# A change to a kernel

A Trainium2 kernel in raw Bass for eight cores. Each change is traced through the code before it is run; then its result is given, and at the end why.

## The inputs

From the reference program:

~~~python
kernel_name = 'mk_vit_tower_d4_tok_img256_r4_aff801'
~~~

The reference program's inputs, by name, type and shape, before any split over the cores:

~~~text
x: float32 [8, 64, 128, 64]
L0_tok_W: float32 [64, 1152]
L0_attn_Wq: float32 [64, 64]
L0_attn_bq: float32 [64]
L0_attn_Wk: float32 [64, 64]
L0_attn_bk: float32 [64]
L0_attn_Wv: float32 [64, 64]
L0_attn_bv: float32 [64]
L0_attn_Wo: float32 [64, 64]
L0_attn_bo: float32 [64]
L0_attn_shift_logits: float32 [4, 4]
L0_attn_alibi_slope: float32 [4]
L0_ffn_router_w: float32 [8, 64]
L0_ffn_w1: float32 [8, 64, 64]
L0_ffn_b1: float32 [8, 64]
L0_ffn_w2: float32 [8, 64, 64]
L0_ffn_b2: float32 [8, 64]
L1_attn_Wq: float32 [64, 64]
L1_attn_Wk: float32 [64, 64]
L1_attn_Wv: float32 [64, 64]
L1_attn_Wm: float32 [64, 64]
L1_attn_W1: float32 [128, 128]
L1_attn_W2: float32 [128, 64]
L1_attn_g1: float32 [64]
L1_attn_b1: float32 [64]
L1_attn_g2: float32 [64]
L1_attn_b2: float32 [64]
L1_ffn_Wg: float32 [8, 64]
L1_ffn_bg: float32 [8]
L1_ffn_W1: float32 [8, 256, 64]
L1_ffn_b1: float32 [8, 256]
L1_ffn_W2: float32 [8, 64, 256]
L1_ffn_b2: float32 [8, 64]
L2_attn_Wq: float32 [64, 64]
L2_attn_Wk: float32 [64, 64]
L2_ffn_Wg: float32 [64, 8]
L2_ffn_bg: float32 [8]
L2_ffn_W1: float32 [8, 64, 256]
L2_ffn_b1: float32 [8, 256]
L2_ffn_W2: float32 [8, 256, 64]
L2_ffn_b2: float32 [8, 64]
L3_attn_Wk: float32 [64, 64]
L3_attn_Wv: float32 [64, 64]
L3_attn_Wr: float32 [64, 64]
L3_attn_Wo: float32 [64, 64]
L3_attn_Wk_ffn: float32 [64, 256]
L3_attn_Wv_ffn: float32 [256, 64]
L3_attn_Wr_ffn: float32 [64, 64]
L3_attn_g1: float32 [64]
L3_attn_b1: float32 [64]
L3_attn_g2: float32 [64]
L3_attn_b2: float32 [64]
L3_attn_spatial_decay: float32 [64]
L3_attn_spatial_first: float32 [64]
L3_ffn_W1: float32 [64, 256]
L3_ffn_b1: float32 [256]
L3_ffn_Wg: float32 [256, 8]
L3_ffn_bg: float32 [8]
L3_ffn_Wd: float32 [8, 256, 64]
L3_ffn_bd: float32 [8, 64]
~~~

## The kernel

This version passes the check below. Parts that the changes do not touch are left out, as marked.

~~~python
import numpy as np
import concourse.bass as bass
from concourse import mybir
from contextlib import ExitStack
F32 = mybir.dt.float32
U32 = mybir.dt.uint32
FR = mybir.dt.float32r
ALU = mybir.AluOpType
ACT = mybir.ActivationFunctionType
AX = mybir.AxisListType.X
B = 1
CORES = 8
C = 64
T_IN = 128
V = 64
PATCH, STRIDE = 16, 8
NP = T_IN // STRIDE
L = V * NP
TT = L // 128
HALF = L // 2
NF = PATCH // 2 + 1
E = 8
HID = 256
EPS = 1e-5
H0, DH0 = 4, 16
SHIFTS = (0, 4, 8, 12)
SMAX = SHIFTS[-1]
WINDOW = 64
QB = 32
NQ = L // QB
KW = QB + WINDOW
SW = KW + SMAX
LP = SMAX + L + WINDOW
MASKED = -30000.0
H1, D1 = 8, 8
ATT_EPS = 1e-6
IMAGES = {
    "tok": [("wk", 8 * C), ("dft", 128)],
# ... lines 39 to 53 stand in the diff
    for name, n in IMAGES[image]:
        out[name] = (at, n)
        at += n
    return out, at
class Memory:
    def __init__(self, nc, ctx):
        self.nc, self.ctx = nc, ctx
        self.stored = nc.alloc_semaphore("stored")
        self.loaded = {n: nc.alloc_semaphore(f"loaded_{n}") for n in (*IMAGES, "ident", "iota")}
        self.split, self.scaled, self.n_split = nc.alloc_semaphore("split"), nc.alloc_semaphore("scaled"), 0
        self.h = self.sb("h", [128, B, TT, C])
        self.ident = self.sb("ident", [128, 128])
        self.halves = self.sb("halves", [128, TT])
        self.eps = self.sb("eps", [128, TT])
        self.carrier = self.sb("carrier", [128, 1])
        self.iota = self.sb("iota", [128, TT, E])
        self.xn = self.sb("xn", [128, TT, C])
        self.xc = self.sb("xc", [128, TT, C])
        self.bs = self.sb("bs", [128, TT, 6])
        self.mv = self.sb("mv", [128, TT, 2])
        self.ve = self.sb("ve", [128, TT])
        self.rs = self.sb("rs", [128, TT])
        self.images = {n: self.sb(f"img_{n}", [128, columns(n)[1]]) for n in IMAGES}
# ... lines 77 to 82 stand in the diff
        return self.ctx.enter_context(self.nc.sbuf_tensor(name, shape, dt))
def per_tile(stat, width=C):
    return stat.unsqueeze(2).to_broadcast([128, stat.shape[1], width])
def of_parity(t, r):
    return t[:, r::2]
def layernorm_vector(nc, dve, mem, m, sems):
    normalise(nc, dve, mem, lambda r: of_parity(mem.h[:, 0], r), lambda r: of_parity(mem.xn, r), m, sems)
def normalise(nc, dve, mem, source, out, m, sems, wait_source=None):
    steps = sems["ln_steps"]
    for r in range(2):
        if wait_source:
# ... lines 94 to 96 left out
        ins.then_inc(steps, 1)
        dve.wait_ge(steps, 4 * m + 2 * r + 1)
# ... lines 99 to 102 left out
        nc.vector.tensor_tensor(of_parity(mem.xc, r), source(r), per_tile(of_parity(mem.mv, r)[:, :, 0]),
                                ALU.subtract).then_inc(steps, 1)
    for r in range(2):
        dve.wait_ge(steps, 4 * m + 2 * r + 2)
# ... lines 107 to 120 left out
def open_sems(nc, ctx, stage, names):
    sems = {n: nc.alloc_semaphore(f"{stage}_{n}") for n in names}
# ... lines 123 to 129 left out
def stage_tok(nc, mem, x, images):
    with ExitStack() as ctx:
        sb = lambda n, s: ctx.enter_context(nc.sbuf_tensor(n, s, F32))
# ... lines 133 to 138 left out
        S = open_sems(nc, ctx, "tok", ("x_even", "x_odd", "edge", "zeroed", "fold_psum", "folded", "next_ready",
                                       "tokens_psum", "tokens_ready", "turned"))
        w = weights_of(mem, "tok")
        wk = w("wk").rearrange("p (g c) -> p g c", c=C)
        fold, out, turned = mem.pairs[0], mem.bank[2], mem.bank[3]
# ... lines 144 to 154 left out
        def _(sp):
# ... lines 156 to 160 left out
            sp.dma_start(mem.ident[:], images["ident"]).then_inc(mem.loaded["ident"], 16)
# ... lines 162 to 175 left out
        def _(dve):
# ... lines 177 to 186 left out
            dve.wait_ge(S["turned"], 1)
            nc.vector.tensor_copy(mem.h[:, 0].rearrange("p t c -> p (t c)"), turned)
        @block.scalar
        def _(act):
# ... lines 191 to 198 left out
            nc.scalar.activation(nxt[0:C, NP // 2 - 1], edge_x[:].unsqueeze(1).to_broadcast([C, STRIDE // 2, V]),
                                 ACT.Copy).then_inc(S["next_ready"], 1)
# ... lines 201 to 206 left out
        def _(pe):
# ... lines 208 to 221 left out
            pe.wait_ge(mem.loaded["ident"], 16)
            for k in range(4):
                pe.wait_ge(S["tokens_ready"], k // 2 + 1)
                last = nc.tensor.transpose(turned[:, 128 * k:128 * k + 128], tokens[:, 128 * k:128 * k + 128],
                                           mem.ident[:])
            last.then_inc(S["turned"], 1)
SPLIT = {"attn0": ("wq", "wk"), "moe0": ("w1", "wr"), "attn1": ("wq", "wkv"), "moe1": ("w1", "wr"), "attn2": ("wqk",),
         "moe2": ("w1", "wr"), "attn3": (), "moe3": ("w1",)}
NEXT = dict(zip(("attn0", "moe0", "attn1", "moe1", "attn2", "moe2", "attn3"),
                ("moe0", "attn1", "moe1", "attn2", "moe2", "attn3", "moe3")))
def split_ahead(nc, pool, mem, stage):
# ... lines 233 to 238 stand in the diff
        pool.wait_ge(mem.scaled, 1)
    for n, name in enumerate(SPLIT[stage]):
        hi, lo = mem.pair_of[stage, name]
        nc.gpsimd.tensor_copy(hi[:], image_part(mem, stage, name)).then_inc(mem.split, 1)
        mem.n_split += 1
        pool.wait_ge(mem.split, mem.n_split)
        nc.gpsimd.tensor_tensor(lo[:], image_part(mem, stage, name), hi[:].bitcast(F32), ALU.subtract)
def image_part(mem, stage, name, rows=slice(0, 128)):
    at, n = columns(stage)[0][name]
# ... lines 248 to 264 stand in the diff
        dif = sb("dif", [128, TT])
        ex = sb("ex", [128, TT, E])
# ... lines 267 to 281 stand in the diff
            if residual:
                pool.wait_ge(S["xn_ready"], 2)
                nc.gpsimd.tensor_tensor(mem.h[:, 0, :, :], mem.h[:, 0, :, :], mem.xn[:], ALU.add
                                        ).then_inc(S["h_plus_xn"], 1)
            if stage in NEXT:
                split_ahead(nc, pool, mem, NEXT[stage])
        def gate(dve):
            k = [0]
            def step(ins):
                k[0] += 1
                ins.then_inc(S["gate"], 1)
            def own():
                dve.wait_ge(S["gate"], k[0])
# ... lines 295 to 299 left out
                step(nc.vector.tensor_tensor(lg[:], scores, w("br").unsqueeze(1).to_broadcast([128, TT, E]), ALU.add))
# ... lines 301 to 308 left out
                ins = nc.vector.max_index(i8[:, t, :], m8[:, t, :], lg[:, t, :])
            step(ins)
            own()
            if top2:
                nc.vector.tensor_tensor(dif[:], m8[:, :, 0], m8[:, :, 1], ALU.subtract).then_inc(S["picked"], 1)
                for n in range(2):
                    step(nc.vector.tensor_tensor(hot[:, n], mem.iota[:], per_tile(i8[:, :, n], E), ALU.is_equal))
                dve.wait_ge(S["exp_ready"], 1)
                step(nc.vector.tensor_scalar(wtop[:, 0], ex[:, :, 0], 0.5, 0.5, ALU.mult, ALU.add))
                step(nc.vector.tensor_scalar(wtop[:, 1], ex[:, :, 0], -0.5, 0.5, ALU.mult, ALU.add))
                own()
# ... lines 320 to 326 stand in the diff
                dve.wait_ge(S["exp_ready"], 1)
                step(nc.vector.tensor_reduce(dif[:], ex[:], AX, ALU.add))
# ... lines 329 to 474 stand in the diff
        for k in range(TT // 2):
            out, tok = banks[r][0:C, 128 * k:128 * k + 128], tokens[:, 2 * k + r, :]
            if k == r == 0:
                last = nc.tensor.matmul(out, tok, mem.ident[:], start=True, stop=True)
            else:
                last = nc.tensor.transpose(out, tok, mem.ident[:])
        last.then_inc(S["turned"], 1)
def in_tiles(xt, rows, r):
    return xt[rows, 512 * r:512 * r + 512]
def in_tokens(xt, rows, r):
# ... lines 485 to 487 left out
def spread_scalar(nc, act, S, banks, xt, order):
    for r in range(2):
        act.wait_ge(S["turned"], r + 1)
        src = banks[r][0:C, :] if order is in_tiles else bank_mv(banks[r][0:C, :])
        nc.scalar.activation(order(xt, slice(0, C), r), src, ACT.Copy).then_inc(S["xh_ready"], 1)
def spread_vector(nc, dve, S, banks, xt, order):
    for r in range(2):
        dve.wait_ge(S["xh_ready"], r + 1)
        src = banks[r][0:C, :] if order is in_tiles else bank_mv(banks[r][0:C, :])
        nc.vector.tensor_tensor(order(xt, slice(C, 128), r), src, order(xt, slice(0, C), r).bitcast(F32),
                                ALU.subtract).then_inc(S["xl_ready"], 1)
XT_SEMS = ("turned", "xh_ready", "xl_ready")
def stage_attn2(nc, mem, stage):
    with ExitStack() as ctx:
        sb = lambda n, s, d=F32: ctx.enter_context(nc.sbuf_tensor(f"{stage}_{n}", s, d))
        xt = sb("xt", [128, L], FR)
# ... lines 504 to 507 left out
        total = sb("total", [128, TT])
# ... lines 509 to 511 left out
        S = open_sems(nc, ctx, stage, LN_SEMS + XT_SEMS + (
            "projected", "high_ready", "low_ready", "scored", "topped", "exped", "p_turned", "pt_ready", "mixed",
            "recip", "added"))
        TQ = mem.bank[0:2]
        SC = mem.pairs[1:3]
        PT = mem.bank[6:8]
# ... lines 518 to 525 left out
        def _(dve):
            layernorm_vector(nc, dve, mem, 0, S)
            spread_vector(nc, dve, S, TQ, xt, in_tiles)
            for n in range(4):
                half = n % 2
                dve.wait_ge(S["high_ready"], n + 1)
                if n < 2:
                    ins = nc.vector.tensor_tensor(qs[C:128, cols(half)], TQ[half][C:128, :],
                                                  qs[C:128, cols(half)].bitcast(F32), ALU.subtract)
                else:
                    ins = nc.vector.tensor_tensor(kl[:, cols(half)], PT[half], kh[:, cols(half)].bitcast(F32), ALU.subtract)
                ins.then_inc(S["low_ready"], 1)
            def maximum(u):
                dve.wait_ge(S["scored"], u + 1)
                nc.vector.tensor_reduce(top[:, u:u + 1], SC[u % 2][:], AX, ALU.max, negate=True).then_inc(S["topped"], 1)
            def copy_pt(u):
                dve.wait_ge(S["p_turned"], 2 * u + 2)
                nc.vector.tensor_copy(pt[:, u % 2, cols(1)], PT[1]).then_inc(S["pt_ready"], 1)
                nc.vector.reciprocal(inverse[:, u:u + 1], total[:, u:u + 1]).then_inc(S["recip"], 1)
# ... lines 545 to 557 left out
        def _(act):
            spread_scalar(nc, act, S, TQ, xt, in_tiles)
            for n in range(4):
                half = n % 2
                act.wait_ge(S["projected"], n + 1)
                to, bank = (qs, TQ[half]) if n < 2 else (kh, PT[half])
                nc.scalar.activation(to[:, cols(half)], bank, ACT.Copy).then_inc(S["high_ready"], 1)
            def exponentials(u):
# ... lines 566 to 568 left out
                nc.scalar.activation(p[:, u % 2, :], SC[u % 2][:], ACT.Exp, bias=top[:, u:u + 1],
                                     accum_out=total[:, u:u + 1]).then_inc(S["exped"], 1)
            def copy_pt(u):
                act.wait_ge(S["p_turned"], 2 * u + 1)
                nc.scalar.activation(pt[:, u % 2, cols(0)], PT[0], ACT.Copy).then_inc(S["pt_ready"], 1)
# ... lines 574 to 579 left out
        def _(pe):
            turn_tensor(nc, pe, mem.xn, mem, S, TQ)
            pe.wait_ge(S["xl_ready"], 2)
            for n in range(4):
                half, wc = n % 2, slice(128 * (n // 2), 128 * (n // 2) + 128)
                out = (TQ if n < 2 else PT)[half]
                nc.tensor.matmul(out, wh[:, wc], xt[:, cols(half)], start=True, stop=False)
                nc.tensor.matmul(out, wl[:, wc], xt[:, cols(half)], start=False, stop=True).then_inc(S["projected"], 1)
            pe.wait_ge(S["low_ready"], 4)
            def score(u):
                if u >= 2:
                    pe.wait_ge(S["exped"], u - 1)
                at = 512 * (u % 2) + 128 * (u // 2)
                for half in range(2):
                    out = SC[u % 2][:, cols(half)]
                    nc.tensor.matmul(out, qs[:, at:at + 128], kh[:, cols(half)], start=True, stop=False)
                    last = nc.tensor.matmul(out, qs[:, at:at + 128], kl[:, cols(half)], start=False, stop=True)
                last.then_inc(S["scored"], 1)
            def turn(u):
# ... lines 599 to 601 left out
                for half in range(2):
                    for c in range(4):
                        at = 512 * half + 128 * c
# ... lines 605 to 623 left out
def stage_attn1(nc, mem, stage):
    with ExitStack() as ctx:
        sb = lambda n, s, d=F32: ctx.enter_context(nc.sbuf_tensor(f"{stage}_{n}", s, d))
        w = weights_of(mem, stage)
        xt = sb("xt", [128, L], FR)
# ... lines 629 to 637 left out
        catt, hidden = sb("catt", [128, L]), sb("hidden", [128, L])
        mn = sb("mn", [128, TT, C])
        S = open_sems(nc, ctx, stage, LN_SEMS + XT_SEMS + (
            "ones", "q_psum", "q_parts", "q_feat", "kv_psum", "k_parts", "k_feat", "v_ready", "kv_sum", "kvm_ready",
            "num_psum", "den_ready", "den_inverse", "num_ready", "msg_turned", "msgt_ready", "merged", "cat_turned",
            "catt_ready", "up", "hidden_ready", "down", "scaled", "h_plus_xn", "h_plus_bias", "kept"))
        T = mem.bank[0:2]
# ... lines 645 to 656 left out
        def _(pool):
# ... lines 658 to 660 left out
            nc.gpsimd.tensor_tensor(mem.h[:, 0], mem.h[:, 0], cat[:, :, 0:C], ALU.add).then_inc(S["h_plus_xn"], 1)
            pool.wait_ge(S["h_plus_xn"], 1)
            nc.gpsimd.tensor_tensor(mem.h[:, 0], mem.h[:, 0], w("b2").unsqueeze(1).to_broadcast([128, TT, C]), ALU.add
                                    ).then_inc(S["h_plus_bias"], 1)
# ... lines 665 to 668 left out
        def _(dve):
# ... lines 670 to 684 left out
            for r in range(2):
# ... lines 686 to 691 left out
                for k in range(TT // 2):
                    ins = nc.vector.tensor_tensor(
# ... lines 694 to 701 left out
            dve.wait_ge(S["h_plus_bias"], 1)
            for r in range(2):
                part, h = of_parity(mn, r), of_parity(mem.h[:, 0], r)
# ... lines 705 to 707 left out
            for r in range(2):
                part, h = of_parity(mn, r), of_parity(mem.h[:, 0], r)
                dve.wait_ge(S["scaled"], r + 1)
                nc.vector.tensor_tensor(h, h, part, ALU.add).then_inc(S["kept"], 1)
        @block.scalar
        def _(act):
            spread_scalar(nc, act, S, T, xt, in_tiles)
            for r in range(2):
# ... lines 716 to 718 left out
                nc.scalar.activation(kr[:, r], kv[:, :, 0:C], ACT.Relu).then_inc(S["k_parts"], 1)
                act.wait_ge(S["ones"], 1)
                nc.scalar.activation(vs[:, r, :, 0:C], kv[:, :, C:2 * C], ACT.Copy).then_inc(S["v_ready"], 1)
            for r in range(2):
                act.wait_ge(S["q_psum"], r + 1)
                nc.scalar.activation(qe[:, cols(r)], Q[r][0:C, :], ACT.Exp)
                nc.scalar.activation(qr[:, cols(r)], Q[r][0:C, :], ACT.Relu).then_inc(S["q_parts"], 1)
            for r in range(2):
                act.wait_ge(S["msg_turned"], r + 1)
                nc.scalar.activation(msgt[:, cols(r)], T[r][0:C, :], ACT.Copy).then_inc(S["msgt_ready"], 1)
# ... lines 729 to 737 left out
            def tile(r, k):
                return slice(512 * r + 128 * k, 512 * r + 128 * k + 128)
# ... lines 740 to 786 left out
                nc.tensor.matmul(Q[r], w("w1"), catt[:, cols(r)], start=True, stop=True).then_inc(S["up"], 1)
# ... lines 788 to 790 left out
                    last = nc.tensor.matmul(MO[r][:, C * k:C * k + C], hidden[:, tile(r, k)], w("w2"),
                                            start=True, stop=True)
                last.then_inc(S["down"], 1)
class Attn0:
    def __init__(self, mem, ctx):
        sb = lambda n, s, d=F32: ctx.enter_context(mem.nc.sbuf_tensor(f"attn0_{n}", s, d))
# ... lines 797 to 803 left out
        self.bias = sb("bias", [128, SW])
        self.bias_pair = sb("bias_high", [128, SW], FR), sb("bias_low", [128, SW], FR)
        self.ident = sb("ident", [128, 128], FR)
# ... lines 807 to 810 left out
        self.zeroed, self.steps, self.exped = (mem.nc.alloc_semaphore(f"early_{n}") for n in ("zeroed", "steps", "setup_exp"))
def attn0_zero(nc, pool, mem):
    own = mem.attn0
# ... lines 814 to 823 left out
    for n, (part, block_at) in enumerate(((64, NQ - 2), (32, NQ - 1), (64, NQ - 1))):
# ... lines 825 to 827 left out
def attn0_setup_vector(nc, dve, mem):
    own = mem.attn0
    w = lambda name: image_part(mem, "attn0", name)
    steps, setup = own.steps, own.setup
# ... lines 832 to 856 left out
    own = mem.attn0
# ... lines 858 to 862 left out
def stage_attn0(nc, mem, stage):
    with ExitStack() as ctx:
        sb = lambda n, s, d=F32: ctx.enter_context(nc.sbuf_tensor(f"{stage}_{n}", s, d))
        w = weights_of(mem, stage)
        xt = sb("xt", [128, L], FR)
        (wqh, wql), (wkh, wkl) = mem.pair_of[stage, "wq"], mem.pair_of[stage, "wk"]
        own = mem.attn0
# ... lines 870 to 877 left out
        S = open_sems(nc, ctx, stage, LN_SEMS + XT_SEMS + (
            "xp_ready", "near_ready", "far_ready", "xs_ready", "qk_psum", "q_ready",
            "k_ready", "v_psum", "v_ready", "scored", "topped", "exped", "mixing", "mixed", "in_window", "p_turned",
            "pt_ready", "valued", "rec_ready", "cn_ready", "cn_masked", "ctx_psum", "ctx_ready", "out_psum", "added"))
        TB = mem.bank[0:2]
        SB = mem.bank[2:4]
        PB = mem.bank[4:6]
        CB = mem.bank[6:8]
# ... lines 886 to 901 left out
                nc.gpsimd.tensor_tensor(p[:, n % 2], p[:, n % 2], w("keep").unsqueeze(1).to_broadcast([128, 4, KW]),
                                        ALU.mult).then_inc(S["in_window"], 1)
# ... lines 904 to 913 left out
        def _(dve):
            layernorm_vector(nc, dve, mem, 0, S)
            spread_vector(nc, dve, S, TB, xt, in_tokens)
            total = xs[:, 0:L]
# ... lines 918 to 938 left out
            def mix(n, k):
                src = e[:, n % 2, :, SMAX - SHIFTS[k]:SMAX - SHIFTS[k] + KW]
# ... lines 941 to 945 left out
                else:
                    dve.wait_ge(S["mixing"], 3 * n + k)
                    ins = nc.vector.scalar_tensor_tensor(p[:, n % 2], src, ws[:, k:k + 1], p[:, n % 2], ALU.mult, ALU.add)
# ... lines 949 to 971 left out
        def _(act):
# ... lines 973 to 989 left out
            def exponentials(n):
# ... lines 991 to 993 left out
                for k in range(4):
                    nc.scalar.activation(e[:, n % 2, k, :], SB[n % 2][:, SW * k:SW * k + SW], ACT.Exp,
                                         bias=top[:, n % 2, k:k + 1]).then_inc(S["exped"], 1)
# ... lines 997 to 1001 left out
            def divided(n):
# ... lines 1003 to 1005 left out
                for k in range(4):
                    ins = nc.scalar.activation(cn[:, n % 2, k, :], sums(n)[:, k, 0:C], ACT.Copy,
                                               scale=rec[:, n % 2, k:k + 1])
# ... lines 1009 to 1028 left out
        def _(pe):
# ... lines 1030 to 1041 left out
            def score(n):
                if n >= 2:
                    pe.wait_ge(S["exped"], 4 * (n - 1))
                for part in own.bias_pair:
                    nc.tensor.matmul(SB[n % 2][:, 0:4 * SW], own.ident[:],
                                     part[:].unsqueeze(1).to_broadcast([128, 4, SW]), start=(part is own.bias_pair[0]),
                                     stop=False)
                for k in range(4):
                    b = 4 * n + k
                    last = nc.tensor.matmul(SB[n % 2][:, SW * k:SW * k + SW],
                                            qd[:, b].rearrange("p h q -> p (h q)"), kt[:, QB * b:QB * b + SW],
                                            start=False, stop=(k == 3))
                last.then_inc(S["scored"], 1)
# ... lines 1055 to 1070 left out
            def gather(n):
                pe.wait_ge(S["cn_masked"], n + 1)
                for k in range(4):
                    at = 128 * (n % 4) + QB * k
                    last = nc.tensor.matmul(TB[n // 4][0:C, at:at + QB], cn[:, n % 2, k, :], w("selq"),
                                            start=True, stop=True)
                last.then_inc(S["ctx_psum"], 1)
# ... lines 1078 to 1098 left out
            for u in range(TT):
                at = 512 * (u % 2) + 128 * (u // 2)
                last = nc.tensor.matmul(SB[0][:, C * u:C * u + C], ctx_t[:, at:at + 128], w("wo", slice(0, C + 1)),
                                        start=True, stop=True)
            last.then_inc(S["out_psum"], 1)
def stage_attn3(nc, mem, stage):
    first_half, second_half = slice(0, C), slice(C, 128)
    with ExitStack() as ctx:
        sb = lambda n, s: ctx.enter_context(nc.sbuf_tensor(f"{stage}_{n}", s, F32))
# ... lines 1108 to 1117 left out
        relu, kk = sb("relu", [128, 4, HALF]), sb("kk", [128, 2, L])
        th, gated = sb("th", [128, TT, C]), sb("gated", [128, TT, C])
        S = open_sems(nc, ctx, stage, LN_SEMS + (
            "consts", "x0_var", "x0_rstd", "x0_ready", "turned", "ht_ready", "kvr", "wkv", "logs", "exps", "sr_ready",
            "sy_ready", "x1_psum", "x1_ready", "turned2", "h2_ready", "up", "relu_ready", "kk_ready", "gate_psum",
            "th_ready", "down", "h_plus_x1", "gated", "kept"))
# ... lines 1124 to 1153 left out
        def _(dve):
# ... lines 1155 to 1158 left out
            nc.vector.tensor_scalar(wu[:, 1:2], w("first"), 1.0 / L, None, ALU.mult).then_inc(S["consts"], 1)
            dve.wait_ge(S["consts"], 1)
            nc.vector.tensor_copy(wrow[:], wu[:, 0:1].to_broadcast([128, HALF])).then_inc(S["consts"], 1)
            normalise(nc, dve, mem, lambda r: of_parity(mem.h[:, 0], r), lambda r: of_parity(z, r), 0, S)
            dve.wait_ge(S["turned"], 2)
            for half in range(2):
                nc.vector.tensor_scalar(in_halves(ht, half, 1), bank_half(ZT[1], half, first_half), w("g1")[first_half],
                                        w("b1")[first_half], ALU.mult, ALU.add).then_inc(S["ht_ready"], 1)
            dve.wait_ge(S["x0_rstd"], 1)
            nc.vector.tensor_tensor(x0[:], mem.xc[:], per_tile(rs0[:]), ALU.mult).then_inc(S["x0_ready"], 1)
            done = [0]
            def step(ins):
                done[0] += 1
                ins.then_inc(S["wkv"], 1)
                return done[0]
# ... lines 1174 to 1190 left out
            nc.vector.tensor_tensor(e2[:], K, o[:, after], ALU.subtract).then_inc(S["logs"], 1)
            n = step(nc.vector.scalar_tensor_tensor(top[:], K, wu[:, 1:2], o[:, before], ALU.add, ALU.max))
            dve.wait_ge(S["wkv"], n)
            nc.vector.tensor_tensor(a1[:], o[:, before], top[:], ALU.subtract).then_inc(S["logs"], 1)
            nc.vector.scalar_tensor_tensor(e1[:], K, wu[:, 1:2], top[:], ALU.add, ALU.subtract).then_inc(S["logs"], 1)
# ... lines 1196 to 1225 left out
            for r in range(2):
                for half in range(2):
                    ins = nc.vector.scalar_tensor_tensor(
# ... lines 1229 to 1245 left out
            for r in range(2):
# ... lines 1247 to 1252 left out
                nc.vector.scalar_tensor_tensor(h, of_parity(gated, r), 0.5, h, ALU.mult, ALU.add).then_inc(S["kept"], 1)
        @block.scalar
        def _(act):
            act.wait_ge(S["turned"], 1)
            for half in range(2):
                nc.scalar.activation(in_halves(ht, half, 0), bank_half(ZT[0], half, first_half), ACT.Identity,
                                     bias=w("b1")[first_half], scale=w("g1")[first_half]).then_inc(S["ht_ready"], 1)
            for n, log in enumerate((a2, e2, a1, e1)):
                act.wait_ge(S["logs"], n + 1)
                nc.scalar.activation(log[:], log[:], ACT.Exp).then_inc(S["exps"], 1)
            act.wait_ge(S["kvr"], 3)
            nc.scalar.activation(sr[:], R, ACT.Tanh, scale=0.5).then_inc(S["sr_ready"], 1)
# ... lines 1265 to 1267 left out
            for n in range(4):
                act.wait_ge(S["up"], n + 1)
                nc.scalar.activation(relu[:, n], UP[n], ACT.Relu).then_inc(S["relu_ready"], 1)
            act.wait_ge(S["gate_psum"], 1)
            nc.scalar.activation(th[:], by_tile(GATE), ACT.Tanh, scale=0.5).then_inc(S["th_ready"], 1)
        @block.tensor
        def _(pe):
            def at(u):
# ... lines 1276 to 1278 left out
            for r in range(2):
# ... lines 1280 to 1282 left out
                last.then_inc(S["turned"], 1)
            pe.wait_ge(S["ht_ready"], 4)
            for bank, name in ((K, "wk"), (VALUE, "wv"), (R, "wr")):
                nc.tensor.matmul(bank, w(name), ht[:], start=True, stop=True).then_inc(S["kvr"], 1)
# ... lines 1287 to 1326 left out
        mem = Memory(nc, ctx)
# ... lines 1328 to 1334 left out
STAGES = ("attn0", "moe0", "attn1", "moe1", "attn2", "moe2", "attn3", "moe3")
def weight_images(a):
    img = {n: np.zeros((128, columns(n)[1]), np.float32) for n in IMAGES}
    def put(image, name, value, r0=0, c0=0):
        at, n = columns(image)[0][name]
        value = np.asarray(value)
        img[image][r0:r0 + value.shape[0], at + c0:at + c0 + value.shape[1]] = value
    def both(image, name, value, c0=0):
        put(image, name, value, 0, c0)
        put(image, name, value, 64, c0)
# ... lines 1345 to 1352 stand in the diff
    parts = a["L0_tok_W"].reshape(C, 2, NF, C)
    parts = np.concatenate([parts[:, 0], parts[:, 1, 1:NF - 1]], 1)
    put("tok", "wk", parts.reshape(8, 128, C).transpose(1, 0, 2).reshape(128, 8 * C))
    both("moe0", "w1", a["L0_ffn_w1"].transpose(1, 0, 2).reshape(C, E * C))
    for e in range(E):
        put("moe0", "w2", a["L0_ffn_w2"][e], 64 * (e % 2), 128 * (e // 2) + 64 * (e % 2))
# ... lines 1359 to 1364 stand in the diff
            ("moe1", w1, w2, a["L1_ffn_Wg"].T, a["L1_ffn_b1"], a["L1_ffn_b2"], a["L1_ffn_bg"]),
            ("moe2", a["L2_ffn_W1"].transpose(1, 0, 2).reshape(C, E * HID),
             a["L2_ffn_W2"].reshape(16, 128, C).transpose(1, 0, 2).reshape(128, 16 * C),
             a["L2_ffn_Wg"], a["L2_ffn_b1"], a["L2_ffn_b2"], a["L2_ffn_bg"])):
        both(name, "w1", w1)
        put(name, "w2", w2)
        both(name, "wr", wr)
        put(name, "b1", b1.reshape(16, 128).T)
        biases(name, b2)
        every(name, "br", br)
# ... lines 1375 to 1404 left out
    def spread(m):
        out = np.zeros((128, m.shape[1]), np.float32)
        for h in range(H0):
            out[32 * h:32 * h + DH0] = m[DH0 * h:DH0 * h + DH0]
        return out
# ... lines 1410 to 1450 left out
~~~

## The check

Each version is built for the chip and then run in the instruction-level simulator with its race detector on. The run must end, and the outputs must be finite and agree with the reference within bounds. A version can fail by a data race, a semaphore race, a deadlock, NaN or inf, wrong values, a read of memory that it has not written, or a refusal by the build. The simulator fills memory that was never written with NaN and refuses most reads of bytes that still belong to an earlier tile. The race detector takes semaphore waits and drains, with what follows from them, as order. Queue order serves between TensorE's matmuls and transposes, except in the row-tile case below; on another engine it does not order a compute instruction's write after an earlier compute instruction's read, whatever the distance. It also counts as data races, when nothing orders them, two engines on one PSUM bank and 32-partition quadrant, reads included; two matmuls from different row tiles of one tiling mode into one bank and quadrant; and two Pool instructions in which different Q7 cores both read or both write the same 16 partitions, the cores being counted from each operand's start partition. A wait on an engine's compute instruction covers its earlier compute instructions. Most reads of SBUF or PSUM bytes last written under another tensor's name are refused, padding included.

## Change 1, to the kernel above

~~~diff
--- before.py
+++ after.py
@@ -39,15 +39,15 @@
     "attn0": [("wq", 128), ("wk", 128), ("wv", C), ("wo", C), ("bq", 1), ("bk", 1), ("slope", 1), ("shift", 4),
               ("svals", 4), ("dist", SW), ("pen", SW), ("headmask", C), ("selq", QB), ("keep", KW),
               ("right", WINDOW)],
-    "moe0": [("w1", E * C), ("w2", 4 * 128), ("wr", E), ("b1", 4), ("b2", E * C)],
+    "moe0": [("w1", E * C), ("w2", 4 * 128), ("wr", E), ("b1", 4), ("b2", 4), ("pick", 4 * 128), ("fold", C)],
     "attn1": [("wq", C), ("wkv", 2 * C), ("wm", C), ("w1", 128), ("w2", C), ("g1", 1), ("b1", 1),
               ("g2", C), ("b2", C), ("head", C)],
-    "moe1": [("w1", E * HID), ("w2", 16 * C), ("wr", E), ("b1", 16), ("b2", E * C), ("br", E)],
+    "moe1": [("w1", E * HID), ("w2", 16 * C), ("wr", E), ("b1", 16), ("b2", 4), ("br", E)],
     "attn2": [("wqk", 256)],
-    "moe2": [("w1", E * HID), ("w2", 16 * C), ("wr", E), ("b1", 16), ("b2", E * C), ("br", E)],
+    "moe2": [("w1", E * HID), ("w2", 16 * C), ("wr", E), ("b1", 16), ("b2", 4), ("br", E)],
     "attn3": [("wk", 128), ("wv", 128), ("wr", 128), ("wo", C), ("wkf", HID), ("wvf", 2 * C), ("wrf", C),
               ("g1", 1), ("b1", 1), ("g2", 1), ("b2", 1), ("decay", 1), ("first", 1)],
-    "moe3": [("w1", HID), ("b1", 2), ("wr", 2 * E), ("w2", 2 * E * C), ("b2", E * C), ("br", E)],
+    "moe3": [("w1", HID), ("b1", 2), ("wr", 2 * E), ("w2", 2 * E * C), ("b2", 4), ("br", E)],
 }
 def columns(image):
     at, out = 0, {}
@@ -77,6 +77,7 @@
         self.pair_of = {(stage, name): tuple(self.sb(f"{stage}_{name}_{part}", [128, columns(stage)[0][name][1]], FR)
                                              for part in ("high", "low"))
                         for stage in SPLIT for name in SPLIT[stage]}
+        self.pick = self.sb("pick", [2 * E, 4 * 128], FR)
         self.pairs = [ctx.enter_context(nc.psum_tensor(f"banks{k}", [128, 1024], F32)) for k in range(4)]
         self.bank = [self.pairs[k // 2][:, 512 * (k % 2):512 * (k % 2) + 512] for k in range(8)]
     def sb(self, name, shape, dt=F32):
@@ -233,6 +234,7 @@
     pool.wait_ge(mem.loaded[stage], 16)
     if stage == "moe0":
         pool.wait_ge(mem.loaded["iota"], 16)
+        nc.gpsimd.tensor_copy(mem.pick[:], image_part(mem, stage, "pick", slice(0, 2 * E)))
     if stage == "attn2":
         wq = image_part(mem, stage, "wqk")[:, 0:128]
         nc.gpsimd.tensor_scalar(wq, wq, C ** -0.5, None, ALU.mult).then_inc(mem.scaled, 1)
@@ -248,17 +250,20 @@
     return mem.images[stage][rows, at:at + n]
 def stage_moe(nc, mem, stage):
     shared, top2, residual, relu = stage == "moe3", stage != "moe3", stage == "moe0", stage == "moe1"
-    per_half = {"moe0": 4, "moe1": 8, "moe2": 8, "moe3": 1}[stage]
-    group = {"moe0": 1, "moe1": 2, "moe2": 2, "moe3": 2}[stage]
-    chunks, steps, ring = per_half * group, 2 * per_half, 4
+    wide = stage in ("moe1", "moe2")
+    per_pair = {"moe0": 1, "moe1": 4, "moe2": 4, "moe3": 0}[stage]
+    PAIRS = E // 2
+    STEPS = 2 * PAIRS
+    n_hid = 4 if shared else STEPS * per_pair
+    ring = {"moe0": 8, "moe1": 8, "moe2": 8, "moe3": 4}[stage]
     with ExitStack() as ctx:
         sb = lambda n, s, d=F32: ctx.enter_context(nc.sbuf_tensor(f"{stage}_{n}", s, d))
         w = weights_of(mem, stage)
-        b1, wr, w2, b2d = w("b1"), w("wr"), w("w2"), w("b2", slice(0, TT * E))
+        b1, wr, w2, b2 = w("b1"), w("wr"), w("w2"), w("b2")
         xt = sb("xt", [128, L], FR)
         w1h, w1l = mem.pair_of[stage, "w1"]
         wrh, wrl = mem.pair_of.get((stage, "wr"), (None, None))
-        hid = sb("hid", [128, ring, group, HALF])
+        hid = sb("hid", [128, ring, HALF])
         lg = sb("lg", [128, TT, E])
         m8 = sb("m8", [128, TT, 8])
         i8 = sb("i8", [128, TT, 8], U32)
@@ -267,15 +272,24 @@
         wtop = sb("wtop", [128, 2, TT])
         hot = sb("hot", [128, 2, TT, E])
         cw = sb("cw", [128, TT, E])
-        cwt = sb("cwt", [TT * E, 128])
-        prod = sb("prod", [128, TT // 2, 512])
-        res = sb("res", [128, TT, C])
+        cw_pair = sb("cw_pair", [128, TT, 2, E], FR)
+        cwt = sb("cwt", [2 * E, L], FR)
+        cwb = sb("cwb", [128, STEPS, HALF])
+        wy = sb("wy", [128, 2, PAIRS, HALF])
         S = open_sems(nc, ctx, stage, LN_SEMS + XT_SEMS + (
             "scored", "gate", "picked", "exp_ready", "weights_ready", "hidden", "hid_ready", "experts",
-            "y_used", "summed", "cwt_psum", "cwt_ready", "bias_psum", "h_plus_xn", "h_plus_bias", "kept"))
-        Y, HB, SC, BB = mem.bank[0:4], mem.bank[4:6], mem.bank[6], mem.bank[7]
-        TB = (SC, BB)
+            "weighed", "summed", "cwt_psum", "cwt_ready", "spread_psum", "spread_ready", "out_psum", "h_plus_xn", "kept"))
+        Y, CB, HB, SC = mem.bank[0:3], mem.bank[3], mem.bank[4:6], mem.bank[6]
+        TB = mem.bank[6:8]
+        CT = OUT = (mem.bank[7], mem.bank[6])
         block = ctx.enter_context(nc.Block())
+        def chunk_of(n):
+            if shared:
+                return n % 2
+            if not wide:
+                return n % PAIRS
+            p, part, e = n // 4 % PAIRS, n // 2 % 2, n % 2
+            return 4 * p + 2 * e + part
         @block.gpsimd
         def _(pool):
             layernorm_pool(nc, pool, mem, 0, S)
@@ -320,7 +334,7 @@
                 for n in range(2):
                     step(nc.vector.tensor_tensor(hot[:, n], hot[:, n], per_tile(wtop[:, n], E), ALU.mult))
                 own()
-                nc.vector.tensor_tensor(cw[:], hot[:, 0], hot[:, 1], ALU.add).then_inc(S["weights_ready"], 1)
+                step(nc.vector.tensor_tensor(cw[:], hot[:, 0], hot[:, 1], ALU.add))
             else:
                 nc.vector.tensor_tensor(lg[:], lg[:], per_tile(m8[:, :, 0], E), ALU.subtract).then_inc(S["picked"], 1)
                 step(nc.vector.tensor_tensor(hot[:, 0], mem.iota[:], per_tile(i8[:, :, 0], E), ALU.is_equal))
@@ -329,146 +343,207 @@
                 own()
                 step(nc.vector.reciprocal(wtop[:, 0], dif[:]))
                 own()
-                nc.vector.tensor_tensor(cw[:], hot[:, 0], per_tile(wtop[:, 0], E), ALU.mult
-                                        ).then_inc(S["weights_ready"], 1)
-            dve.wait_ge(S["weights_ready"], 1)
-        def combine(dve, g):
-            def weigh(n):
-                dve.wait_ge(S["experts"], TT // 2 * ((g + 1) * per_half - 1) + n + 1)
-                if g:
-                    dve.wait_ge(S["summed"], n + 1)
-                nc.vector.tensor_tensor(prod[:, n, :].rearrange("p (e d) -> p e d", d=C),
-                                        Y[n].rearrange("p (e d) -> p e d", d=C),
-                                        cw[:, 2 * n + g, :].unsqueeze(2).to_broadcast([128, E, C]), ALU.mult
-                                        ).then_inc(S["y_used"], 1)
-            def total(n):
-                dve.wait_ge(S["y_used"], 4 * g + n + 1)
-                nc.vector.tensor_reduce(res[:, 2 * n + g, :], prod[:, n, :].rearrange("p (e d) -> p d e", d=C),
-                                        AX, ALU.add).then_inc(S["summed"], 1)
-            for n in range(4):
-                weigh(n)
-                if g and n:
-                    total(n - 1)
-            for n in range(4) if g == 0 else (3,):
-                total(n)
-            if g == 0:
-                add_bias(dve)
-            dve.wait_ge(S["summed"], 4 * g + 4)
-            dve.wait_ge(S["h_plus_bias"], 1)
-            half = of_parity(mem.h[:, 0], g)
-            nc.vector.tensor_tensor(half, half, of_parity(res, g), ALU.add).then_inc(S["kept"], 1)
-        def add_bias(dve):
-            dve.wait_ge(S["bias_psum"], 1)
+                step(nc.vector.tensor_tensor(cw[:], hot[:, 0], per_tile(wtop[:, 0], E), ALU.mult))
+            own()
+            step(nc.vector.tensor_copy(cw_pair[:, :, 0], cw[:]))
+            own()
+            nc.vector.tensor_tensor(cw_pair[:, :, 1], cw[:], cw_pair[:, :, 0].bitcast(F32), ALU.subtract
+                                    ).then_inc(S["weights_ready"], 1)
+        def weigh(dve, k):
+            g, p = k // PAIRS, k % PAIRS
+            dve.wait_ge(S["experts"], k + 1)
+            dve.wait_ge(S["spread_ready"], k + 1)
+            nc.vector.scalar_tensor_tensor(wy[:, g, p], Y[k % 3], b2[:, p:p + 1], cwb[:, k], ALU.add, ALU.mult
+                                           ).then_inc(S["weighed"], 1)
+            if wide and p in (1, 2):
+                dve.wait_ge(S["weighed"], k + 1)
+                if p == 2:
+                    dve.wait_ge(S["summed"], 2 * g + 1)
+                nc.vector.tensor_tensor(wy[:, g, 0], wy[:, g, 0], wy[:, g, p], ALU.add).then_inc(S["summed"], 1)
+        def keep(dve, g):
+            dve.wait_ge(S["out_psum"], g + 1)
             if residual:
                 dve.wait_ge(S["h_plus_xn"], 1)
-            nc.vector.tensor_tensor(mem.h[:, 0], mem.h[:, 0], BB.rearrange("p (t c) -> p t c", c=C), ALU.add
-                                    ).then_inc(S["h_plus_bias"], 1)
+            half = of_parity(mem.h[:, 0], g)
+            nc.vector.tensor_tensor(half, half, OUT[g][:, 0:256].rearrange("p (t c) -> p t c", c=C), ALU.add
+                                    ).then_inc(S["kept"], 1)
         @block.vector
         def _(dve):
             layernorm_vector(nc, dve, mem, 0, S)
             spread_vector(nc, dve, S, TB, xt, in_tiles)
             gate(dve)
-            combine(dve, 0)
-            combine(dve, 1)
-        score_at, pick_at, turn_at = {"moe0": (1, 3, 3), "moe3": (2, 2, 2)}.get(stage, (4, 5, 6))
+            for k in range(STEPS):
+                weigh(dve, k)
+                if k == 5:
+                    keep(dve, 0)
+            keep(dve, 1)
         @block.scalar
         def _(act):
             spread_scalar(nc, act, S, TB, xt, in_tiles)
-            for k in range(steps + 1):
-                if k < steps:
-                    if k >= ring:
-                        act.wait_ge(S["experts"], TT // 2 * (k - ring + 1))
-                    for c in range(group):
-                        act.wait_ge(S["hidden"], k * group + c + 1)
-                        chunk = k % per_half * group + c
-                        nc.scalar.activation(hid[:, k % ring, c, :], HB[(k * group + c) % 2],
-                                             ACT.Relu if relu else ACT.Gelu,
-                                             bias=b1[:, chunk:chunk + 1]).then_inc(S["hid_ready"], 1)
-                if k == pick_at:
-                    act.wait_ge(S["picked"], 1)
-                    if top2:
-                        nc.scalar.activation(ex[:, :, 0], dif[:], ACT.Tanh, scale=0.5).then_inc(S["exp_ready"], 1)
-                    else:
-                        nc.scalar.activation(ex[:], lg[:], ACT.Exp).then_inc(S["exp_ready"], 1)
-                if k == turn_at:
-                    act.wait_ge(S["cwt_psum"], 1)
-                    nc.scalar.activation(cwt[:], SC[0:TT * E, 128:256], ACT.Copy).then_inc(S["cwt_ready"], 1)
+            def evict(n):
+                if n >= ring:
+                    act.wait_ge(S["experts"], (n - ring) // per_pair + 1)
+                act.wait_ge(S["hidden"], n + 1)
+                chunk = chunk_of(n)
+                nc.scalar.activation(hid[:, n % ring], HB[n % 2], ACT.Relu if relu else ACT.Gelu,
+                                     bias=b1[:, chunk:chunk + 1]).then_inc(S["hid_ready"], 1)
+            def choose():
+                act.wait_ge(S["picked"], 1)
+                if top2:
+                    nc.scalar.activation(ex[:, :, 0], dif[:], ACT.Tanh, scale=0.5).then_inc(S["exp_ready"], 1)
+                else:
+                    nc.scalar.activation(ex[:], lg[:], ACT.Exp).then_inc(S["exp_ready"], 1)
+            def turned():
+                for g in range(2):
+                    act.wait_ge(S["cwt_psum"], g + 1)
+                    nc.scalar.activation(cwt[:, 512 * g:512 * g + 512], CT[g][0:2 * E], ACT.Copy).then_inc(S["cwt_ready"], 1)
+            def spread(k):
+                act.wait_ge(S["spread_psum"], k + 1)
+                nc.scalar.activation(cwb[:, k], CB, ACT.Copy).then_inc(S["spread_ready"], 1)
+            if wide:
+                for n in range(8):
+                    evict(n)
+                choose()
+                for n in range(8, 12):
+                    evict(n)
+                turned()
+                for k in range(2):
+                    spread(k)
+                for n in range(12, n_hid):
+                    evict(n)
+                    if n % 2 and n // 2 - 4 < STEPS:
+                        spread(n // 2 - 4)
+            else:
+                for n in range(n_hid):
+                    evict(n)
+                choose()
+                turned()
+                for k in range(STEPS):
+                    spread(k)
         @block.tensor
         def _(pe):
             def at(t):
                 return 512 * (t % 2) + 128 * (t // 2)
             def score():
                 if shared:
-                    pe.wait_ge(S["hid_ready"], steps * group)
+                    pe.wait_ge(S["hid_ready"], n_hid)
                 pe.wait_ge(S["xl_ready"], 2)
                 for t in range(TT):
                     out = SC[:, t * E:(t + 1) * E]
                     if shared:
-                        for c in range(group):
-                            last = nc.tensor.matmul(out, hid[:, t % 2, c, 128 * (t // 2):128 * (t // 2) + 128],
-                                                    wr[:, c * E:(c + 1) * E], start=(c == 0), stop=(c == group - 1))
+                        for c in range(2):
+                            last = nc.tensor.matmul(out, hid[:, 2 * (t % 2) + c, 128 * (t // 2):128 * (t // 2) + 128],
+                                                    wr[:, c * E:(c + 1) * E], start=(c == 0), stop=(c == 1))
                     else:
                         tok = xt[:, at(t):at(t) + 128]
                         nc.tensor.matmul(out, tok, wrh[:], start=True, stop=False)
                         last = nc.tensor.matmul(out, tok, wrl[:], start=False, stop=True)
                 last.then_inc(S["scored"], 1)
-            def hidden(k):
-                g = k // per_half
-                if k % per_half == 0:
+            def hidden(n):
+                half = n_hid // 2
+                g = n // half
+                if n % half == 0:
                     pe.wait_ge(S["xl_ready"], g + 1)
-                for c in range(group):
-                    n, chunk = k * group + c, k % per_half * group + c
-                    if n >= 2:
-                        pe.wait_ge(S["hid_ready"], n - 1)
-                    src = xt[:, 512 * g:512 * g + 512]
-                    nc.tensor.matmul(HB[n % 2], w1h[:, 128 * chunk:128 * chunk + 128], src, start=True, stop=False)
-                    nc.tensor.matmul(HB[n % 2], w1l[:, 128 * chunk:128 * chunk + 128], src, start=False, stop=True
-                                     ).then_inc(S["hidden"], 1)
-            def experts(k, tiles=range(TT // 2)):
-                g, e = k // per_half, k % per_half
-                pe.wait_ge(S["hid_ready"], (k + 1) * group)
-                for n in tiles:
-                    if g and e == 0:
-                        pe.wait_ge(S["y_used"], n + 1)
-                    for c in range(group):
-                        hk = hid[:, k % ring, c, 128 * n:128 * n + 128]
-                        if stage == "moe0":
-                            out, wc = Y[n][:, 128 * e:128 * e + 128], w2[:, 128 * e:128 * e + 128]
-                        elif shared:
-                            out, wc = Y[n], w2[:, 512 * c:512 * c + 512]
-                        else:
-                            out, wc = Y[n][:, e * C:(e + 1) * C], w2[:, (e * group + c) * C:(e * group + c + 1) * C]
-                        last = nc.tensor.matmul(out, hk, wc, start=(c == 0), stop=(c == group - 1))
+                if n >= 2:
+                    pe.wait_ge(S["hid_ready"], n - 1)
+                chunk = chunk_of(n)
+                src = xt[:, 512 * g:512 * g + 512]
+                nc.tensor.matmul(HB[n % 2], w1h[:, 128 * chunk:128 * chunk + 128], src, start=True, stop=False)
+                nc.tensor.matmul(HB[n % 2], w1l[:, 128 * chunk:128 * chunk + 128], src, start=False, stop=True
+                                 ).then_inc(S["hidden"], 1)
+            def experts(k, part=None):
+                g, p = k // PAIRS, k % PAIRS
+                out = Y[k % 3]
+                if k >= 3 and part in (None, 0):
+                    pe.wait_ge(S["weighed"], k - 2)
+                if wide:
+                    pe.wait_ge(S["hid_ready"], 4 * k + (2 if part == 0 else 4))
+                    for e in range(2):
+                        last = nc.tensor.matmul(out[C * e:C * e + C], w2[:, C * (4 * p + 2 * e + part):C * (4 * p + 2 * e + part) + C],
+                                                hid[:, (4 * k + 2 * part + e) % ring], start=(part == 0), stop=(part == 1))
+                    if part == 1:
+                        last.then_inc(S["experts"], 1)
+                elif shared:
+                    for c in range(2):
+                        last = nc.tensor.matmul(out, w2[:, 512 * c + 128 * p:512 * c + 128 * p + 128], hid[:, 2 * g + c],
+                                                start=(c == 0), stop=(c == 1))
                     last.then_inc(S["experts"], 1)
+                else:
+                    pe.wait_ge(S["hid_ready"], k + 1)
+                    nc.tensor.matmul(out, w2[:, 128 * p:128 * p + 128], hid[:, k], start=True, stop=True
+                                     ).then_inc(S["experts"], 1)
             def turn_weights():
                 pe.wait_ge(S["weights_ready"], 1)
-                nc.tensor.matmul(SC[0:TT * E, 128:256], cw[:].rearrange("p t e -> p (t e)"), mem.ident[:],
-                                 start=True, stop=True).then_inc(S["cwt_psum"], 1)
-            def sum_biases():
-                pe.wait_ge(S["cwt_ready"], 1)
-                nc.tensor.matmul(BB, cwt[:], b2d, start=True, stop=True).then_inc(S["bias_psum"], 1)
+                for g in range(2):
+                    for m in range(TT // 2):
+                        last = nc.tensor.transpose(CT[g][0:2 * E, 128 * m:128 * m + 128],
+                                                   cw_pair[:, 2 * m + g].bitcast(F32).rearrange("p a e -> p (a e)"), mem.ident[:])
+                    last.then_inc(S["cwt_psum"], 1)
+            def spread(k):
+                g, p = k // PAIRS, k % PAIRS
+                pe.wait_ge(S["cwt_ready"], g + 1)
+                if k:
+                    pe.wait_ge(S["spread_ready"], k)
+                nc.tensor.matmul(CB, mem.pick[:, 128 * p:128 * p + 128], cwt[:, 512 * g:512 * g + 512],
+                                 start=True, stop=True).then_inc(S["spread_psum"], 1)
+            def gather(k):
+                g, p = k // PAIRS, k % PAIRS
+                if wide and p < 3:
+                    pe.wait_ge(S["summed"], 2 * g + 2)
+                else:
+                    pe.wait_ge(S["weighed"], k + 1)
+                for m in range(TT // 2):
+                    last = nc.tensor.matmul(OUT[g][:, C * m:C * m + C], wy[:, g, p, 128 * m:128 * m + 128], image_part(mem, "moe0", "fold"),
+                                            start=(p == m == 0), stop=(p == 3), skip_group_check=True)
+                if p == 3:
+                    last.then_inc(S["out_psum"], 1)
             turn_tensor(nc, pe, mem.xn, mem, S, TB)
-            for k in range(steps + 1):
-                if k < steps:
-                    hidden(k)
-                if shared:
-                    continue
-                if k == score_at:
+            if wide:
+                for k in range(STEPS + 1):
+                    for part in range(2):
+                        if k < STEPS:
+                            for e in range(2):
+                                hidden(4 * k + 2 * part + e)
+                        if k == 0 and part == 1:
+                            score()
+                        if k == 2 and part == 1:
+                            turn_weights()
+                            spread(0)
+                            spread(1)
+                        if k >= 3 and k < STEPS + 1:
+                            at = 2 * (k - 3) + part
+                            if at + 2 < STEPS:
+                                spread(at + 2)
+                        if k >= 1:
+                            experts(k - 1, part)
+                    if k == 5:
+                        gather(0)
+                        gather(3)
+                gather(4)
+                gather(7)
+            else:
+                if not shared:
+                    for n in range(2):
+                        hidden(n)
                     score()
-                if k >= 1:
-                    experts(k - 1)
-                if k == turn_at:
-                    turn_weights()
-                if k == turn_at + 1:
-                    sum_biases()
-            if shared:
-                experts(0, range(2))
-                score()
-                experts(0, range(2, TT // 2))
+                    for n in range(2, n_hid):
+                        hidden(n)
+                else:
+                    for n in range(n_hid):
+                        hidden(n)
+                    score()
+                for k in range(3):
+                    experts(k)
                 turn_weights()
-                experts(1, range(1))
-                sum_biases()
-                experts(1, range(1, TT // 2))
+                spread(0)
+                spread(1)
+                for k in range(3, STEPS):
+                    spread(k - 1)
+                    experts(k)
+                    gather(k - 3)
+                spread(STEPS - 1)
+                for k in range(STEPS - 3, STEPS):
+                    gather(k)
 def turn_tensor(nc, pe, tokens, mem, S, banks):
     for r in range(2):
         pe.wait_ge(S["xn_ready"], r + 1)
@@ -1345,8 +1420,7 @@
     def every(image, name, row):
         put(image, name, np.broadcast_to(np.asarray(row).reshape(1, -1), (128, np.asarray(row).size)))
     def biases(image, b2):
-        for t in range(TT):
-            put(image, "b2", b2, E * t, C * t)
+        put(image, "b2", np.asarray(b2).reshape(4, 128).T)
     angle = 2 * np.pi * np.outer(np.arange(NF), np.arange(PATCH)) / PATCH
     dft = np.concatenate([np.cos(angle), -np.sin(angle)[1:NF - 1]]) / PATCH ** 0.5
     put("tok", "dft", np.kron(np.eye(8), dft).astype(np.float32))
@@ -1359,6 +1433,8 @@
         put("moe0", "b1", a["L0_ffn_b1"][e][:, None], 64 * (e % 2), e // 2)
     both("moe0", "wr", a["L0_ffn_router_w"].T)
     biases("moe0", a["L0_ffn_b2"])
+    put("moe0", "pick", np.tile(np.repeat(np.eye(E), C, axis=1), (2, 1)))
+    both("moe0", "fold", np.eye(C))
     w1 = a["L1_ffn_W1"].transpose(2, 0, 1).reshape(C, E * HID)
     w2 = a["L1_ffn_W2"].transpose(0, 2, 1).reshape(16, 128, C).transpose(1, 0, 2).reshape(128, 16 * C)
     for name, w1, w2, wr, b1, b2, br in (
~~~

### Trace

1. The hunks in order.
 - Images: `b2` shrinks to 4 columns in moe0 to moe3; moe0 gains `pick` (512) and `fold` (64).
 - Memory: new `mem.pick` [16, 512] FR.
 - `split_ahead`: Pool copies `pick` for moe0.
 - `stage_moe` header: ring of 8 (4 in moe3), `hid` [128, ring, 512], new `cw_pair`, `cwt` [16, 1024], `cwb`, `wy`. Banks are Y 0-2, CB 3, HB 4-5, SC 6, TB 6-7, CT = OUT = (7, 6).
 - Gate: `cw` is split into a high and a low part.
 - DVE: `weigh` and `keep` replace `combine`. ACT: `evict`, `choose`, `turned`, `spread`. PE: experts produce feature-major output, then `turn_weights`, `spread`, `gather`.
 - Host: new `biases`, `pick`, `fold`.

2. Layout of the new operands. `b2.reshape(4,128).T` puts experts 2p and 2p+1 in column p, 64 rows each. `pick` column 128p+c selects row 2p + c//64 and is tiled twice, so `cwt` rows 0-7 (high) and 8-15 (low) are summed. Y partition C*e+c is expert 2p+e. `(Y + b2) * cwb` is therefore the weighted output with bias. `fold` is two stacked 64x64 identities, so `gather` adds the two experts. The layouts agree.

3. Does `chunk_of` match `experts` in the wide stages? For n = 4k+2part+e it gives 4p+2e+part, which is expert 2p+e and half `part`. w2 is read at C*(4p+2e+part) and hid at `(4k + 2 * part + e) % ring`. These agree. n_hid is 32 and half is 16, so g = k//4 as well. In moe0 chunk = n%4, with w2 block-diagonal per 128 columns. In moe3 hid[2g+c] pairs with w2 at 512c+128p, the same expert columns as the old 512-wide read.

4. PSUM bits for wide Y. `start=(part == 0)` is issued for partitions 0-63 and then for 64-127. The Trainium skill's PSUM page limits the clear to the bank and the quadrants written, so the e=1 start leaves quadrants 0-1 alone. In `gather`, start is true only at p=m=0 and the output covers all 128 partitions; m=1..3 find clear bits and overwrite, and later p add. In wide stages p=0 then p=3 run, giving wy0+wy1+wy2 and wy3. `stop` at p=3 with `skip_group_check=True` fits.

5. Wide PE against ACT. k=0 issues hidden 0-3 and score. k=1 issues hidden 4-7 and experts(0), so experts=1. k=2: hidden 8,9, experts(1,0), hidden 10,11, turn_weights, spread(0), spread(1), experts(1,1). ACT runs evict 0-7, choose, evict 8-11 (experts>=1, available), turned, spread 0 and 1. Evict 12 needs experts>=2, which follows PE spread(1); that needs spread_ready 1, which ACT gives before evict 12. No cycle.

6. Middle and last trips. k=3 part 0: hidden 12,13, spread(2) waits spread_ready 2, already given. Part 1: hidden 14 waits hid_ready 13, evict 12 has experts=2; spread(3) waits spread_ready 3, from ACT's spread(2) after n=13. k=5 part 1: hidden 22,23, then spread(7) waits 7; ACT's spread(6) comes after n=21, where evict 20 needs experts>=4, met by experts(3,1) at k=4. ACT's spread(7) follows n=23, matching PE. Evict 28 needs experts 6, given at k=6, before hidden 30 waits hid_ready 29. This closes too.

7. Y reuse: `pe.wait_ge(S["weighed"], k - 2)` covers weigh(k-3), the same bank. It is skipped for part 1, which continues the group. DVE's keep(0) sits after weigh(5) (experts 6, issued at k=6) and waits out_psum 1 from gather(3) at k=5. gather(0) needs summed 2, after weigh(2), which needs experts 3 and spread_ready 3. gather(4) needs summed 4 after weigh(6), whose experts(6,1) is issued at k=7. None of these waits is circular.

8. moe0: PE issues hidden 0-7 and score, experts 0-2, turn_weights, spread 0-1. Then at k=3: spread(2), experts(3) with weighed 1, gather(0) with weighed 1. ACT evicts all eight first, without ring waits. At k=6 spread(5) lets weigh(5) proceed; gather(3) gives out_psum 1; keep(0) passes; k=7 needs only weighed 5. moe3 has the same loop, and score's `hid_ready` wait of 4 covers every hid read of experts.

9. Bank sharing. SC (6) is written after xl_ready 2, so the TB readers are done. CT[1] is bank 6 too: turn_weights waits weights_ready, after the gate's score reads. CT[0] is bank 7, and ACT reads it while PE writes bank 6. Could gather(0) hit ACT still reading CT[0]? PE's spread(0) has waited cwt_ready 1. For OUT[1], spread(4) has waited cwt_ready 2. keep(0) reads bank 7 while gather(4) writes bank 6. CB is rewritten only after spread_ready k.

10. SBUF hazards. hid slot n%8: evict waits experts (n-8)//4+1, whose increment is on the last part-1 matmul, after all reads of that k. cwb and wy have one slot per k. The in-place sum on wy[g,0] waits weighed k+1, and at p=2 also summed 2g+1. `cw_pair` high is read after `own()`. DVE's write of h follows its LN waits, and in moe0 `h_plus_xn`. The removed `h_plus_bias` wait guarded a write that is gone.

11. Python name: `at = 2 * (k - 3) + part` rebinds the function `at` in the same scope as `score()`. Does score call an integer? It runs at k=0 and the rebinding starts at k=3, so no. The non-wide branch never assigns it.

12. Legality. `cwt`, `pick` and `cw_pair` are FR outputs of ACT, Pool and DVE; the FR matmul has both operands FR. The transposes take F32 views with the F32 ident, output [16,128]. wy and fold are both F32. scalar_tensor_tensor has one PSUM tensor. `pick` is written by Pool from its loaded image on partitions 0-15, before the later `split` increments, and is read a stage later. The open_sems body and block ends are left out.

13. Space. Images come to about 49.8 KB and pairs 44.7 KB, with about 8 KB of other Memory tensors. A moe stage is about 60 KB: hid, cwb and wy 16 KB each, xt and cwt 4 KB each. That is about 163 KB, against roughly 208 KiB. Attn0's part is left out, so its total cannot be closed. Semaphores grow by one per moe stage.

14. Weighing: no fault follows from the printed lines. The riskiest new access is bank 6/7 used as TB, SC, CT and OUT; `pe.wait_ge(S["cwt_ready"], g + 1)` and the weights_ready wait close it. Remaining doubt lies in unseen space and the builder's view of the two column-half groups. The forecast is a pass.

Verdict before the run: it passes the check (chance of passing: 82 in 100).

### Result

The version passed the check. It also gave the right result on a Trainium2 chip.

## Why change 1 passed

A near version failed with a data race:

~~~text
PsumBankConflict: PSUM bank conflict (core 0): DVE READ(banks3) and the earlier PE WRITE(banks3) both use PSUM bank 7, partitions 0-31, and nothing orders them: the earlier instruction is PE instruction #307 and engine DVE is only synchronized with PE instructions through #301.
Prior Instruction I-1141 :  PE Matmult out=[dt.float32@banks3_set+960:[[1024, 128], [1, 64]]] in=[dt.float32@img_moe0_set+1552:[[1616, 128], [1, 64]], dt.float32@moe0_wy_set+2432:[[4096, 128], [1, 128]]] start_tensor_calc=False stop_tensor_calc=False tile_size=(128, 128) tile_position=(0, 0) 
[cut]
~~~

From that version to this one:

~~~diff
--- before.py
+++ after.py
@@ -280,7 +280,7 @@
             "scored", "gate", "picked", "exp_ready", "weights_ready", "hidden", "hid_ready", "experts",
             "weighed", "summed", "cwt_psum", "cwt_ready", "spread_psum", "spread_ready", "out_psum", "h_plus_xn", "kept"))
-        Y, CB, HB, SC, OUT = mem.bank[0:3], mem.bank[3], mem.bank[4:6], mem.bank[6], mem.bank[7]
-        TB = (SC, OUT)
-        CT = (mem.bank[7], mem.bank[6])
+        Y, CB, HB, SC = mem.bank[0:3], mem.bank[3], mem.bank[4:6], mem.bank[6]
+        TB = mem.bank[6:8]
+        CT = OUT = (mem.bank[7], mem.bank[6])
         block = ctx.enter_context(nc.Block())
         def chunk_of(n):
@@ -366,5 +366,5 @@
                 dve.wait_ge(S["h_plus_xn"], 1)
             half = of_parity(mem.h[:, 0], g)
-            nc.vector.tensor_tensor(half, half, OUT[:, 256 * g:256 * g + 256].rearrange("p (t c) -> p t c", c=C), ALU.add
+            nc.vector.tensor_tensor(half, half, OUT[g][:, 0:256].rearrange("p (t c) -> p t c", c=C), ALU.add
                                     ).then_inc(S["kept"], 1)
         @block.vector
@@ -494,7 +494,6 @@
                     pe.wait_ge(S["weighed"], k + 1)
                 for m in range(TT // 2):
-                    at = 256 * g + C * m
-                    last = nc.tensor.matmul(OUT[:, at:at + C], wy[:, g, p, 128 * m:128 * m + 128], image_part(mem, "moe0", "fold"),
-                                            start=(k == m == 0), stop=(p == 3), skip_group_check=True)
+                    last = nc.tensor.matmul(OUT[g][:, C * m:C * m + C], wy[:, g, p, 128 * m:128 * m + 128], image_part(mem, "moe0", "fold"),
+                                            start=(p == m == 0), stop=(p == 3), skip_group_check=True)
                 if p == 3:
                     last.then_inc(S["out_psum"], 1)
~~~

The weakest place is the output accumulation. `keep(dve, 0)` reads group 0 while TensorE has already moved on to group 1. DVE waits only `S["out_psum"]` at 1, which covers gather(3). In moe0, PE then runs spread(6), experts(7) and gather(4); those waits ask for no more than `weighed` 5 and `spread_ready` 6, and none waits on `kept`. `CT = OUT = (mem.bank[7], mem.bank[6])` keeps this right: `keep(dve, 0)` reads bank 7 while gather(4) writes bank 6.

The near version held both groups in bank 7, at `OUT[:, 256 * g:256 * g + 256]`. Its message names PE's write at `banks3` +960. That is column 448 of bank 7, or 256 + 64·3, with `wy` at 2432 = 2048 + 384: gather(4), m=3. The DVE reader is `keep(dve, 0)`: `spread_vector` reads bank 7 before any gather, and `keep(dve, 1)` waits for `out_psum` 2, which gather(7) gives. Six matmuls separate #301 from #307: spread(6), experts(7) and the four of gather(4), so #301 is gather(3)'s last.

The rule is stated by the PSUM skill page and the message: two engines on one bank and quadrant need an order, even at disjoint columns.

Reusing bank 6 needs its own cover. `weights_ready` puts the score reads before `turn_weights`, and `cwt_ready` 2 puts ACT's copy before gather(4). With two banks, `start=(p == m == 0)` gives each group its own start.

The trace in hindsight. The forecast was right. Step 9 decided it: "keep(0) reads bank 7 while gather(4) writes bank 6", with `cwt_ready` covering the earlier ACT reads. Steps 5 to 8 recount correctly, and so do the image and pair totals in step 13 (49,796 and 44,736 bytes).

Step 13 is false in "about 8 KB of other Memory tensors": the printed ones, `pick` included, come to 9,348 bytes per partition. The rough 163 KB total barely moves.

Step 13 rested on left-out lines for attn0's tensors, and step 12 left the `open_sems` body and block ends open. The result settles the space doubt and the builder's acceptance of the two 64-partition groups in Y; the chip's right result agrees with their sums.

To carry over. When a change lets one PSUM result be evacuated while TensorE accumulates the next, check that the two use different banks or quadrants or that a wait orders them; disjoint columns of one bank and quadrant do not suffice.
